# A change to a kernel

A Trainium2 kernel in raw Bass. Each change is traced through the code before it is run; then its result is given, and at the end why.

## The inputs

The reference program's inputs, by name, type and shape:

~~~text
L0_attn_x: float32 [1, 8192, 512]
L0_attn_wq: float32 [512, 512]
L0_attn_bq: float32 [512]
L0_attn_wk: float32 [512, 512]
L0_attn_bk: float32 [512]
L0_attn_wv: float32 [512, 512]
L0_attn_bv: float32 [512]
L0_attn_wbeta: float32 [512, 16]
L0_attn_bbeta: float32 [16]
L0_attn_wo: float32 [512, 512]
L0_attn_bo: float32 [512]
L0_attn_w1: float32 [512, 2048]
L0_attn_b1: float32 [2048]
L0_attn_w2: float32 [2048, 512]
L0_attn_b2: float32 [512]
L0_attn_ln1_scale: float32 [512]
L0_attn_ln2_scale: float32 [512]
L0_ffn_Win: float32 [512, 64]
L0_ffn_bin_: float32 [64]
L0_ffn_W1: float32 [64, 16]
L0_ffn_b1: float32 [64, 16]
L0_ffn_W2: float32 [64, 16]
L0_ffn_b2: float32 [64]
L0_ffn_Wout: float32 [64, 512]
L0_ffn_bout: float32 [512]
~~~

## The kernel

This version passes the check below. Parts that the changes do not touch are left out, as marked.

~~~python
from contextlib import ExitStack
import concourse.mybir as mybir
import numpy as np
F32 = mybir.dt.float32
F32R = mybir.dt.float32r
ALU = mybir.AluOpType
ACT = mybir.ActivationFunctionType
AX = mybir.AxisListType
P = 128
D = 512
NF = D // P
HEADS, HD = 16, 32
GROUPS = HEADS // 4
DFF = 2048
NM = DFF // P
TOK = 512
NB = TOK // P
SUP = 1024
CH = 32
NC = SUP // CH
NU = GROUPS * NC
TC = TOK // CH
TU = GROUPS * TC
P1, V1, K1, Q1, KT1 = range(5)
B2, P2, V2, K2, Q2 = range(5)
WIDE = 3 * CH
LN_EPS, RMS_EPS, NORM_EPS = 1e-5, 1e-6, 1e-6
SHORT = {"allow_slow_non_contiguous": True}
C_ID, C_GM, C_BD, C_EYE, C_POW, C_END = 0, 128, 192, 196, 228, 244
def shape_constants():
# ... lines 31 to 34 left out
    c[:, C_ID:C_GM] = np.eye(P)
    c[:, C_GM:C_GM + 32] = -1.0 * (j < i)
    c[:, C_GM + 32:C_BD] = j <= i
    c[:, C_BD:C_EYE] = (p // 32)[:, None] == np.arange(4)
    c[:, C_EYE:C_POW] = j == i
    c[:, C_POW:C_POW + 8] = -0.5
    c[:, C_POW + 8:C_END] = 0.5
    return c
PROJ = [("b", 0)] + [(k, g4) for g4 in range(GROUPS) for k in ("v", "q", "k")]
PROJ_AT = {kg: j for j, kg in enumerate(PROJ)}
KINDS = ("v", "q", "k")
H_BANK, X_BANK, WIN_BANK = (3, 4, 3, 5), (5, 4, 3, 4), 5
# ... lines 47 to 63 stand in the diff
    return slots
def macaron(nc, a, consts, out, x1_d, z_d, heads_d, beta_d, lt_d):
    T = a["L0_attn_x"].shape[1]
    NT, NS = T // TOK, T // SUP
    CHUNKS = NS * NC
    NBLK = T // P
    x_v = a["L0_attn_x"].rearrange("a (t b p) d -> (a t) p b d", b=NB, p=P)
    out_v = out.rearrange("a (t b p) d -> (a t) p b d", b=NB, p=P)
    x1_v = x1_d.rearrange("(t b p) d -> t p b d", b=NB, p=P)
# ... lines 73 to 76 left out
    def row(v, n):
        return v.rearrange("(o n) -> o n", o=1).broadcast_to([P, n])
    def flat(v):
        return v.rearrange("p u j -> p (u j)")
    def heads(b):
        return b.rearrange("p h j -> p (h j)")
    with ExitStack() as top:
        def sems(names):
            return [top.enter_context(nc.semaphore(n)) for n in names.split()]
        def sbuf(stack, name, shape, dt=F32):
            return stack.enter_context(nc.sbuf_tensor(name, shape, dt))
        bank = [top.enter_context(nc.psum_tensor(f"bank{i}", [P, 512], F32)) for i in range(8)]
        cst = sbuf(top, "cst", [P, C_END])
        win = sbuf(top, "win", [P, NF, P])
# ... lines 91 to 97 left out
        ident = cst[:, C_ID:C_GM]
        gmask = cst[:, C_GM:C_BD].rearrange("p (s i) -> p s i", s=2)
        bdmask = cst[:, C_BD:C_EYE]
        eye = cst[:, C_EYE:C_POW]
        neg_half, pos_half = cst[:, C_POW:C_POW + 4], cst[:, C_POW + 8:C_POW + 9]
        d_par, o_zb2, a_half, v_fold, done1, done2 = sems("d_par o_zb2 a_half v_fold done1 done2")
        PAR = 16 * 15
        d_x, d_x1, (p_win, p_wout) = sems("d_x0 d_x1"), sems("d_s0 d_s1"), sems("p_win p_wout")
        d_stage = sems(" ".join(f"d_stage{i}" for i in range(8)))
        STAGED2 = 32
        STAGED3 = [48] * 4 + [16] * 4
        with ExitStack() as st:
# ... lines 110 to 113 left out
            bs = sbuf(st, "bs", [P, TC, CH])
            bg1 = [sbuf(st, f"bg{i}", [P, TC, GROUPS]) for i in range(2)]
# ... lines 116 to 118 left out
            stage1 = [flat(b[:, n * TC:(n + 1) * TC, :]) for b in (kbuf, ltb) for n in range(GROUPS)]
            wp = {n: (sbuf(st, f"w{n}_hi", [P, NF, D], F32R), sbuf(st, f"w{n}_lo", [P, NF, D], F32R))
                  for n in KINDS}
            wbeta = rawk[:, 0:TC, :].rearrange("p (k x) c -> p k (x c)", k=NF)
# ... lines 123 to 141 left out
        d_beta, (d_w1,) = sems("d_beta0 d_beta1"), sems("d_w")
        d_hb = {k: sems(" ".join(f"d_hb_{k}{g}" for g in range(GROUPS))) for k in ("k", "vq", "gram")}
        SMALL1 = 16 * 9
        p_xt, p_ht, p_proj, p_gram = sems("p_xt p_ht p_proj p_gram")
        a_y0, a_y1, a_xT, a_hi, a_relu, a_ev, a_sq, a_bd, a_whi, a_wb = sems(
            "a_y0 a_y1 a_xT a_hi a_relu a_ev a_sq a_bd a_whi a_wb")
        v_bn0, v_ag0, v_nm0, v_xb, v_g, v_x1, v_bn1, v_ag1, v_nm1, v_ri, v_h, v_lo = sems(
            "v_bn0 v_ag0 v_nm0 v_xb v_g v_x1 v_bn1 v_ag1 v_nm1 v_ri v_h v_lo")
        v_bs, v_V, v_K, v_nrm, v_rn, v_kn, v_KT, v_kbT, v_lt, v_P, v_wbc, v_wb, v_wlo = sems(
            "v_bs v_V v_K v_nrm v_rn v_kn v_KT v_kbT v_lt v_P v_wbc v_wb v_wlo")
        o_z, o_rs0, o_rs1, o_ri, o_bg, o_pow, o_kb, o_bd = sems("o_z o_rs0 o_rs1 o_ri o_bg o_pow o_kb o_bd")
        def units(g4):
            return slice(g4 * TC, (g4 + 1) * TC)
        def product(e, o, lhs, rhs, first, last):
            e.matmul(o, lhs[0], rhs[0], start=first, stop=False)
            e.matmul(o, lhs[0], rhs[1], start=False, stop=False)
            return e.matmul(o, lhs[1], rhs[0], start=False, stop=last)
# ... lines 159 to 238 left out
        def pe_project(e):
            released = {}
            def bank_free(bk):
                if bk in released:
                    e.wait_ge(*released[bk])
# ... lines 244 to 274 left out
            def project(t, j):
                kind, g4 = PROJ[j]
# ... lines 277 to 342 left out
        def act_project(e):
            def norm0(t, b):
# ... lines 345 to 348 left out
                e.activation(Y[i][:, b, :], X[i][:, b, :], ACT.Identity, bias=nm1[0][:, b:b + 1],
                             scale=rs1[0][:, b:b + 1]).then_inc(a_y0, 1)
            def norm1(t, b):
# ... lines 352 to 355 left out
                e.activation(Y[i][:, b, :], X[i][:, b, :], ACT.Identity, bias=nm1[1][:, b:b + 1],
                             scale=rs1[1][:, b:b + 1]).then_inc(a_y1, 1)
# ... lines 358 to 362 left out
            def h_turned(t, f):
# ... lines 364 to 369 left out
                e.activation(hT1[0][:, f, :], bank[H_BANK[f]][:, :], ACT.Copy,
                             scale=ln1[:, f:f + 1]).then_inc(a_hi, 1)
            def relus(t, *hs):
                for h in hs:
# ... lines 374 to 379 left out
                    e.activation(relu1[h % 2][:, :], bank[WIN_BANK][:, :], ACT.Relu, bias=b1t[:, h:h + 1],
                                 scale=w1t[:, h:h + 1]).then_inc(a_relu, 1)
            def evict(t, j):
                kind, g4 = PROJ[j]
# ... lines 384 to 425 left out
            def spread(t, g4):
                for n in (4 * g4, 4 * g4 + 2):
                    k = n % 4
                    e.wait_ge(v_kbT, 4 * t + g4 + 1)
                    if 16 * t + n >= 4:
                        e.wait_ge(p_gram, 16 * t + n - 3)
                    for h in range(4):
                        m = e.activation(bdk[k][:, :, h, :], rawk[:, 4 * n:4 * n + 4, :], ACT.Copy,
                                         scale=bdmask[:, h:h + 1])
                    m.then_inc(a_bd, 1)
# ... lines 436 to 537 left out
        def dve_project(e):
# ... lines 539 to 642 left out
            def mask(t, n):
# ... lines 644 to 805 left out
        def pool_project(e):
            def deviation0(t):
                e.wait_ge(v_ag0, t + 1)
                e.tensor_scalar(rs1[0][:, :], mv1[0][:, :, 1], LN_EPS, None, ALU.add).then_inc(o_rs0, 1)
# ... lines 810 to 813 left out
            def deviation1(t):
# ... lines 815 to 817 left out
                e.tensor_scalar(rs1[1][:, :], mv1[1][:, :, 1], LN_EPS, None, ALU.add).then_inc(o_rs1, 1)
# ... lines 819 to 823 left out
            def betas(t):
# ... lines 825 to 828 left out
                e.tensor_copy(bg1[t % 2][:, :, :], bs[:, :, 0:GROUPS]).then_inc(o_bg, 1)
            def root(t, g4):
                e.wait_ge(v_nrm, 4 * t + g4 + 1)
                e.tensor_tensor(nrm[:, units(g4)], nrm[:, units(g4)], pos_half.broadcast_to([P, TC]),
                                ALU.pow).then_inc(o_pow, 1)
            def beta_k(t, g4):
# ... lines 835 to 837 left out
                e.tensor_tensor(kbuf[:, u, :], hb[:, K1, u, :],
                                bg1[t % 2][:, :, g4:g4 + 1].broadcast_to([P, TC, HD]), ALU.mult).then_inc(o_kb, 1)
            def spread(t, g4):
                for n in (4 * g4 + 1, 4 * g4 + 3):
                    e.wait_ge(v_kbT, 4 * t + g4 + 1)
                    if 16 * t + n >= 4:
                        e.wait_ge(p_gram, 16 * t + n - 3)
                    e.tensor_tensor(bdk[n % 4][:, :, :, :],
                                    rawk[:, 4 * n:4 * n + 4, :].unsqueeze(2).broadcast_to([P, 4, 4, CH]),
                                    bdmask.unsqueeze(1).unsqueeze(3).broadcast_to([P, 4, 4, CH]),
                                    ALU.mult).then_inc(o_bd, 1)
# ... lines 849 to 855 left out
            for t in range(NT):
# ... lines 857 to 862 left out
                if t:
                    spread(t - 1, 1)
                    beta_k(t - 1, 3)
                    spread(t - 1, 2)
                root(t, 0)
                beta_k(t, 0)
                if t:
                    spread(t - 1, 3)
# ... lines 871 to 877 left out
                spread(t, 0)
            beta_k(NT - 1, 2)
            root(NT - 1, 3)
            spread(NT - 1, 1)
            beta_k(NT - 1, 3)
            spread(NT - 1, 2)
            spread(NT - 1, 3)
        with ExitStack() as st:
            wo = sbuf(st, "wo_hi", [P, NF, D], F32R), sbuf(st, "wo_lo", [P, NF, D], F32R)
# ... lines 887 to 905 stand in the diff
            zb = [sbuf(st, f"zb{i}", [P, D]) for i in range(2)]
            stat2 = [sbuf(st, f"stat2{i}", [P, 6]) for i in range(2)]
            mv2 = [sbuf(st, f"mv2{i}", [P, 2]) for i in range(2)]
# ... lines 909 to 952 stand in the diff
                e.dma_start(bg2[i][:, :, :], beta_d[t]).then_inc(d_hd[i], 16)
            def load_x1(blk):
                i = blk % 2
                if blk >= 2:
                    e.wait_ge(a_y2, blk - 1)
                else:
                    e.wait_ge(v_wolo, 4)
                e.dma_start(x1b[i][:, :], x1_d[blk * P:(blk + 1) * P, :]).then_inc(d_x1b[i], 16)
            def store_z(blk):
                e.wait_ge(v_z, blk + 1)
                e.dma_start(z_d[blk * P:(blk + 1) * P, :], zb[blk % 2][:, :]).then_inc(d_z[blk % 2], 16)
            load_system(0)
            load_tile(0)
            for k in range(NF):
# ... lines 967 to 1088 stand in the diff
                e.wait_ge(p_turn, 8 * s + n + 1)
# ... lines 1090 to 1128 stand in the diff
                if blk >= 2:
                    e.wait_ge(d_z[i], 16 * (blk // 2))
                e.activation(zb[i][:, :], x1b[i][:, :], ACT.Identity, bias=nm2[i][:, 0:1],
                             scale=rs2[i][:, 0:1]).then_inc(a_y2, 1)
# ... lines 1133 to 1220 stand in the diff
                e.bn_stats(stat2[i][:, :], x1b[i][:, :]).then_inc(v_bn2, 1)
                e.wait_ge(v_bn2, blk + 1)
                if blk >= 2:
                    e.wait_ge(a_y2, blk - 1)
                e.bn_aggr(mv2[i][:, :], stat2[i][:, :]).then_inc(v_ag2, 1)
            def shift(blk):
                i = blk % 2
                e.wait_ge(o_rs2, 2 * blk + 2)
                e.scalar_tensor_tensor(nm2[i][:, :], mv2[i][:, 0:1], -1.0, rs2[i][:, :],
                                       ALU.mult, ALU.mult).then_inc(v_nm2, 1)
            def add_out(blk):
# ... lines 1232 to 1301 stand in the diff
                if blk >= 2:
                    e.wait_ge(a_y2, blk - 1)
                e.tensor_scalar(rs2[i][:, :], mv2[i][:, 1:2], LN_EPS, None, ALU.add).then_inc(o_rs2, 1)
                e.wait_ge(o_rs2, 2 * blk + 1)
                e.tensor_tensor(rs2[i][:, :], rs2[i][:, :], neg_half[:, 0:1], ALU.pow).then_inc(o_rs2, 1)
            def add_bo(blk):
                i = blk % 2
                e.wait_ge(a_y2, blk + 1)
# ... lines 1310 to 1340 stand in the diff
            b1m = sbuf(st, "b1m", [P, NM])
            ln2 = sbuf(st, "ln2", [P, NF])
            b2b = sbuf(st, "b2b", [P, D])
            hT3 = sbuf(st, "h2_hi", [P, NF, TOK], F32R), sbuf(st, "h2_lo", [P, NF, TOK], F32R)
            xT3 = sbuf(st, "x2T", [P, NF, TOK])
            Z = [sbuf(st, f"Z{i}", [P, NB, D]) for i in range(2)]
            H = sbuf(st, "H", [P, NB, D])
            gl = [sbuf(st, f"gl{i}", [P, TOK]) for i in range(2)]
            gh = [(sbuf(st, f"gh{i}", [P, TOK], F32R), sbuf(st, f"glo{i}", [P, TOK], F32R)) for i in range(2)]
# ... lines 1350 to 1356 left out
        stage3 = [xT3[:, f, :] for f in range(NF)] + [Z[1][:, b, :] for b in range(NB)]
        pieces3 = []
        for n in range(4):
            c = slice(n * D, (n + 1) * D)
            pieces3 += [(a["L0_attn_w1"][k * P:(k + 1) * P, c], w1[0][:, k, c], w1[1][:, k, c]) for k in range(NF)]
# ... lines 1362 to 1364 left out
        d_H, d_w3 = sems("d_H d_w3")
        SMALL3 = 16 * 3
        p_ht3, p_xt3, p_up, p_down = sems("p_ht3 p_xt3 p_up p_down")
        a_whi3, a_ss, a_hi3, a_xT3, a_gl, a_gh, a_y3, a_relu3 = sems(
            "a_whi3 a_ss a_hi3 a_xT3 a_gl a_gh a_y3 a_relu3")
        v_wlo3, v_ms, v_hs, v_lo3, v_gl, v_x2, v_bn3, v_ag3, v_nm3, v_g3, v_o = sems(
            "v_wlo3 v_ms v_hs v_lo3 v_gl v_x2 v_bn3 v_ag3 v_nm3 v_g3 v_o")
        o_ms, o_zx, o_sb, o_rs3, o_xb3 = sems("o_ms o_zx o_sb o_rs3 o_xb3")
        def sp_dense(e):
# ... lines 1374 to 1379 left out
            def load_x1(t):
                e.wait_ge(p_ht3, 4 * t + 4)
                if t:
                    e.wait_ge(p_xt3, 4 * t)
                e.dma_start(H[:, :, :], x1_v[t]).then_inc(d_H, 16)
# ... lines 1385 to 1395 left out
            for t in range(NT):
                load_x1(t)
# ... lines 1398 to 1404 left out
        def pe_dense(e):
            released = {}
            def bank_free(bk):
                if bk in released:
                    e.wait_ge(*released[bk])
# ... lines 1410 to 1494 left out
        def act_dense(e):
# ... lines 1496 to 1504 left out
            def h_turned(t, f):
# ... lines 1506 to 1511 left out
                e.activation(hT3[0][:, f, :], bank[6 + f % 2][:, :], ACT.Copy, scale=ln2[:, f:f + 1]).then_inc(a_hi3, 1)
# ... lines 1513 to 1522 left out
            def normalize(t, b):
                if b == 0:
                    e.wait_ge(v_nm3, t + 1)
                    if t + 1 < NT:
                        e.wait_ge(p_ht3, 4 * (t + 1) + 4)
                    e.wait_ge(o_zx, 4 * t + 4)
                e.activation(H[:, b, :], Z[t % 2][:, b, :], ACT.Identity, bias=nm3[:, b:b + 1],
                             scale=rs3[:, b:b + 1]).then_inc(a_y3, 1)
# ... lines 1531 to 1538 left out
            def relus(t, *hs):
                for h in hs:
# ... lines 1541 to 1544 left out
                    e.activation(relu3[h % 2][:, :], bank[6][:, :], ACT.Relu, bias=b1t[:, h:h + 1],
                                 scale=w1t[:, h:h + 1]).then_inc(a_relu3, 1)
# ... lines 1547 to 1586 left out
        def dve_dense(e):
# ... lines 1588 to 1619 left out
            def shift(t):
                e.wait_ge(o_rs3, 2 * t + 2)
                e.scalar_tensor_tensor(nm3[:, :], mv3[:, :, 0], -1.0, rs3[:, :], ALU.mult, ALU.mult).then_inc(v_nm3, 1)
# ... lines 1623 to 1683 left out
        def pool_dense(e):
# ... lines 1685 to 1697 left out
            def deviation(t):
                e.wait_ge(v_ag3, t + 1)
                if t:
                    e.wait_ge(a_y3, 4 * t)
                e.tensor_scalar(rs3[:, :], mv3[:, :, 1], LN_EPS, None, ALU.add).then_inc(o_rs3, 1)
                e.wait_ge(o_rs3, 2 * t + 1)
                e.tensor_tensor(rs3[:, :], rs3[:, :], neg_half, ALU.pow).then_inc(o_rs3, 1)
# ... lines 1705 to 1723 left out
        def _(e):
# ... lines 1725 to 1740 left out
        def _(e):
# ... lines 1742 to 1747 left out
        def _(e):
# ... lines 1749 to 1754 left out
        def _(e):
# ... lines 1756 to 1761 left out
        def _(e):
# ... lines 1763 to 1771 left out
def kernel(**inputs):
# ... lines 1773 to 1786 left out
    T = shape[1]
# ... lines 1788 to 1792 left out
    lt_d = nc.dram_tensor("lt_scratch", (T // SUP, P, GROUPS, NC, CH), f32).ap()
# ... lines 1794 to 1796 left out
~~~

## The check

Each version is built for the chip and then run in the instruction-level simulator with its race detector on. The run must end, and the outputs must be finite and agree with the reference within bounds. A version can fail by a data race, a semaphore race, a deadlock, NaN or inf, wrong values, a read of memory that it has not written, or a refusal by the build. The simulator fills memory that was never written with NaN and refuses most reads of bytes that still belong to an earlier tile. The race detector takes semaphore waits and drains, with what follows from them, as order. Queue order serves between TensorE's matmuls and transposes, except in the row-tile case below; on another engine it does not order a compute instruction's write after an earlier compute instruction's read, whatever the distance. It also counts as data races, when nothing orders them, two engines on one PSUM bank and 32-partition quadrant, reads included; two matmuls from different row tiles of one tiling mode into one bank and quadrant; and two Pool instructions in which different Q7 cores both read or both write the same 16 partitions, the cores being counted from each operand's start partition. A wait on an engine's compute instruction covers its earlier compute instructions. Most reads of SBUF or PSUM bytes last written under another tensor's name are refused, padding included.

## Change 1, to the kernel above

~~~diff
--- before.py
+++ after.py
@@ -47,17 +47,18 @@
 TURNS = (("h", 0), ("h", 1), ("x", 0), ("g", 0), ("h", 2), ("g", 1), ("x", 1), ("h", 3),
          ("g", 2), ("x", 2), ("g", 3), ("x", 3))
 def solver_slots():
-    dma, turn = 6144, 1024
-    steps = [("dma", 0, dma)] + [("turn", n, turn) for n in range(CH // 4)]
+    turn = 1024
+    steps = [("turn", n, turn) for n in range(CH // 4)]
     for j in range(1, CH - 1):
         w = 4 * (CH - 1 - j) * j + 64
         steps += [("mul", j, w), ("add", j, w)]
     steps += [("back", n, turn) for n in range(CH // 4)]
-    share = sum(w for _, _, w in steps) / (NC - 2)
+    halves = 2 * (NC - 4) - 2
+    share = sum(w for _, _, w in steps) / halves
     slots, credit, at = [[] for _ in range(2 * NC)], 0, 0
-    for half in range(2 * NC):
-        credit += share / 2
-        while at < len(steps) and (credit > 0 or half >= 2 * NC - 4):
+    for half in range(halves + 1):
+        credit += share
+        while at < len(steps) and (credit > 0 or half == halves):
             credit -= steps[at][2]
             slots[half].append(steps[at][:2])
             at += 1
@@ -887,19 +888,12 @@
             bo = sbuf(st, "bo", [P, D])
             hd = [sbuf(st, f"hd{i}", [P, 5, TU, CH]) for i in range(2)]
             bg2 = [sbuf(st, f"bg2{i}", [P, TC, GROUPS]) for i in range(2)]
-            lt = [sbuf(st, f"lt{i}", [P, NU, CH]) for i in range(2)]
-            sysb = sbuf(st, "sysb", [P, CH, 4, CH])
+            lt = [sbuf(st, f"lt{i}", [P, NU, CH]) for i in range(3)]
+            sysf = sbuf(st, "sysf", [P, CH * (P + 1)])
             tmp = sbuf(st, "tmp", [P, 4, 16 * 15])
-            bdn = [sbuf(st, f"bdn{i}", [P, 4, 4, CH]) for i in range(2)]
-            bdu = [sbuf(st, f"bdu{i}", [P, 4, 4, CH]) for i in range(3)]
-            bdr = [sbuf(st, f"bdr{i}", [P, 4, 4, CH]) for i in range(3)]
-            ur = [sbuf(st, f"ur{i}", [P, 4, 2, HD]) for i in range(2)]
-            op = [sbuf(st, f"op{i}", [P, 4, 2, HD]) for i in range(3)]
-            gt = [sbuf(st, f"gt{i}", [P, 4, CH]) for i in range(3)]
-            psi = [sbuf(st, f"psi{i}", [P, 4, HD]) for i in range(3)]
-            fi = [sbuf(st, f"fi{i}", [P, 4, HD]) for i in range(3)]
-            sT = [sbuf(st, f"sT{i}", [P, 4, HD]) for i in range(2)]
-            oT = [sbuf(st, f"oT{i}", [P, GROUPS, P]) for i in range(2)]
+            nR = [sbuf(st, f"nR{i}", [P, 4, GROUPS, CH]) for i in range(2)]
+            de = [sbuf(st, f"de{i}", [P, GROUPS, HD]) for i in range(2)]
+            sT = [sbuf(st, f"sT{i}", [P, GROUPS, HD]) for i in range(2)]
             oh = [(sbuf(st, f"oT_hi{i}", [P, GROUPS, P], F32R), sbuf(st, f"oT_lo{i}", [P, GROUPS, P], F32R))
                   for i in range(2)]
             x1b = [sbuf(st, f"x1b{i}", [P, D]) for i in range(2)]
@@ -909,44 +903,37 @@
             rs2 = [sbuf(st, f"rs2{i}", [P, 1]) for i in range(2)]
             nm2 = [sbuf(st, f"nm2{i}", [P, 1]) for i in range(2)]
         stage2 = [b[:, :] for b in x1b + zb]
+        sysb = sysf[:, 0:CH * P].rearrange("p (i h j) -> p i h j", i=CH, h=4)
+        diagonal = sysf[:, :].rearrange("p (i x) -> p i x", x=P + 1)[:, :, 0:P].rearrange(
+            "p i (h j) -> p i h j", h=4)[:, :, :, 0]
         SLOTS = solver_slots()
         SOLVES = 2 * (CH - 2)
-        UR, OUT_U, OUT_R = 4, 5, 1
-        OWN, STEP = 2, 4
-        DONE = 3 + STEP
+        B_WO, B_R, B_TURN, B_DELTA, B_STATE, B_OUT = 0, 1, 3, (4, 5), 6, (7, 2)
         (d_bo,) = sems("d_bo")
-        d_hd, d_lt, d_x1b, d_z = sems("d_hd0 d_hd1"), sems("d_lt0 d_lt1"), sems("d_xb0 d_xb1"), sems("d_z0 d_z1")
-        p_turn, p_back, p_prod, p_outr, p_outu, p_step, p_acr, p_wo = sems(
-            "p_turn p_back p_prod p_outr p_outu p_step p_acr p_wo")
-        a_wohi, a_sys, a_lt, a_bdn, a_op, a_y2, a_ohi = sems("a_wohi a_sys a_lt a_bdn a_op a_y2 a_ohi")
-        v_wolo, v_sol, v_ur, v_fi, v_gt, v_psi, v_state, v_oT, v_bn2, v_ag2, v_nm2, v_z = sems(
-            "v_wolo v_sol v_ur v_fi v_gt v_psi v_state v_oT v_bn2 v_ag2 v_nm2 v_z")
-        o_sol, o_B, o_bdr, o_bdu, o_rs2, o_yb, o_olo = sems("o_sol o_B o_bdr o_bdu o_rs2 o_yb o_olo")
-        def ready_block(c, lag):
-            blk, at = divmod(c - DONE - lag, 4)
-            return (blk, at) if 0 <= blk < NBLK else (None, at)
+        d_hd, d_lt, d_x1b, d_z = sems("d_hd0 d_hd1"), sems("d_lt0 d_lt1 d_lt2"), sems("d_xb0 d_xb1"), sems("d_z0 d_z1")
+        p_turn, p_back, p_R, p_delta, p_state, p_o, p_wo = sems("p_turn p_back p_R p_delta p_state p_o p_wo")
+        a_wohi, a_sys, a_lt, a_R, a_delta, a_state, a_y2, a_ohi = sems(
+            "a_wohi a_sys a_lt a_R a_delta a_state a_y2 a_ohi")
+        v_wolo, v_sol, v_olo, v_bn2, v_ag2, v_nm2, v_z = sems("v_wolo v_sol v_olo v_bn2 v_ag2 v_nm2 v_z")
+        o_s0, o_sol, o_B, o_rs2, o_yb = sems("o_s0 o_sol o_B o_rs2 o_yb")
         def solver_steps(c, half, *kinds):
             s = c // NC + 1
             if s >= NS:
                 return []
             return [(s, kind, n) for kind, n in SLOTS[2 * (c % NC) + half] if kind in kinds]
-        def unit(b, c, n):
-            return b.rearrange("p (g c) j -> p g c j", g=GROUPS)[:, :, c % n, :]
-        def wide(bk, n):
-            return bank[bk][:, n * WIDE:(n + 1) * WIDE].rearrange("p (s j) -> p s j", s=3)
-        def narrow(bk):
-            return bank[bk][:, 0:4 * WIDE].rearrange("p (g s j) -> p g s j", g=4, s=3)
+        def heads_at(c):
+            h, l = hd[(c // TC) % 2], lt[(c // NC) % 3]
+            return (lambda r, k, n: h[r, k, n * TC + c % TC, :]), (lambda r, n: l[r, n * NC + c % NC, :])
         def sp_delta(e):
             def load_system(s):
-                if s >= 2:
-                    e.wait_ge(a_bdn, (s - 1) * NC)
-                e.dma_start(lt[s % 2][:, :, :].rearrange("p (g c) i -> p g c i", g=GROUPS),
-                            lt_d[s]).then_inc(d_lt[s % 2], 16)
+                if s >= 3:
+                    e.wait_ge(p_delta, (s - 2) * NC)
+                e.dma_start(lt[s % 3][:, :, :].rearrange("p (g c) i -> p g c i", g=GROUPS),
+                            lt_d[s]).then_inc(d_lt[s % 3], 16)
             def load_tile(t):
                 i = t % 2
                 if t >= 2:
-                    e.wait_ge(p_outu, TC * (t - 1))
-                    e.wait_ge(v_gt, TC * (t - 1))
+                    e.wait_ge(p_o, TC // 4 * (t - 1))
                 e.dma_start(hd[i][:, P2:Q2 + 1, :, :], heads_d[t]).then_inc(d_hd[i], 16)
                 if t >= 2:
                     e.wait_ge(o_B, 4 * (t - 1))
@@ -967,122 +954,148 @@
                 e.dma_start(stage2[k], a["L0_attn_wo"][k * P:(k + 1) * P, :]).then_inc(d_stage[k], 16)
             e.dma_start(bo[:, :], row(a["L0_attn_bo"], D)).then_inc(d_bo, 16)
             load_tile(1)
-            for c in range(CHUNKS + STEP + 6):
-                blk, at = ready_block(c, -2)
-                if at == 0 and blk is not None:
-                    load_x1(blk)
-                blk, at = ready_block(c, 6)
-                if at == 0 and blk is not None:
-                    store_z(blk)
-                for half in range(2):
-                    for s, _, _ in solver_steps(c, half, "dma"):
-                        load_system(s)
-                if c % TC == 2 and c // TC >= 1 and c // TC + 1 < NT:
+            load_system(1)
+            load_x1(0)
+            for c in range(CHUNKS + 9):
+                blk, at = divmod(c, 4)
+                if at == 0 and c % NC == 0 and c // NC + 2 < NS:
+                    load_system(c // NC + 2)
+                if at == 1 and 0 <= blk - 2 < NBLK:
+                    store_z(blk - 2)
+                if at == 2 and c % TC == 2 and 1 <= c // TC < NT - 1:
                     load_tile(c // TC + 1)
+                if at == 3 and blk + 1 < NBLK:
+                    load_x1(blk + 1)
         def pe_delta(e):
             released = {}
             def bank_free(bk):
                 if bk in released:
                     e.wait_ge(*released[bk])
             def turn_system(s, n):
-                bk = 2 + n % 2
                 if n == 0:
-                    e.wait_ge(d_lt[s % 2], 16 * (s // 2 + 1))
-                bank_free(bk)
+                    e.wait_ge(d_lt[s % 3], 16 * (s // 3 + 1))
+                bank_free(B_TURN)
                 for i in range(4):
-                    m = e.transpose(bank[bk][:, i * P:(i + 1) * P], lt[s % 2][:, :, 4 * n + i], ident)
+                    m = e.transpose(bank[B_TURN][:, i * P:(i + 1) * P], lt[s % 3][:, :, 4 * n + i], ident)
                 m.then_inc(p_turn, 1)
-                released[bk] = a_sys, 8 * s + n + 1
+                released[B_TURN] = a_sys, 8 * s + n + 1
             def turn_back(s, n):
-                bk = 2 + n % 2
                 if n == 0:
                     e.wait_ge(v_sol, SOLVES * (s + 1))
-                    if s == 0:
-                        e.wait_ge(o_sol, SOLVES)
-                bank_free(bk)
+                    e.wait_ge(o_sol, (SOLVES + 1) * (s + 1))
+                bank_free(B_TURN)
                 for i in range(4):
-                    m = e.transpose(bank[bk][:, i * P:(i + 1) * P],
+                    m = e.transpose(bank[B_TURN][:, i * P:(i + 1) * P],
                                     sysb[:, 4 * n + i, :, :].rearrange("p h j -> p (h j)"), ident)
                 m.then_inc(p_back, 1)
-                released[bk] = a_lt, 8 * s + n + 1
+                released[B_TURN] = a_lt, 8 * s + n + 1
             def solver(c, half):
                 for s, kind, n in solver_steps(c, half, "turn", "back"):
                     if kind == "turn":
                         turn_system(s, n)
                     else:
                         turn_back(s, n)
-            def products(c):
-                k, h = c % 2, hd[(c // TC) % 2]
-                e.wait_ge(a_bdn, c + 1)
-                bank_free(UR)
-                e.wait_ge(o_B, 4 * (c // TC) + 4)
-                for n in range(4):
-                    m = e.matmul(wide(UR, n), heads(bdn[k][:, n, :, :]), h[:, V2:Q2 + 1, n * TC + c % TC, :],
-                                 start=True, stop=True)
-                m.then_inc(p_prod, 1)
-                released[UR] = v_ur, c + 1
-            def within(c):
-                k, h = c % 3, hd[(c // TC) % 2]
-                e.wait_ge(o_bdr, c + 1)
-                bank_free(OUT_R)
-                for n in range(4):
-                    m = e.matmul(wide(OUT_R, n), heads(bdr[k][:, n, :, :]), h[:, B2:V2 + 1, n * TC + c % TC, :],
-                                 start=True, stop=True)
-                m.then_inc(p_outr, 1)
-                released[OUT_R] = v_gt, c + 1
-                e.wait_ge(o_bdu, c + 1)
-                bank_free(OUT_U)
-                for n in range(4):
-                    m = e.matmul(wide(OUT_U, n), heads(bdu[k][:, n, :, :]), h[:, B2:V2 + 1, n * TC + c % TC, :],
-                                 start=True, stop=True)
-                m.then_inc(p_outu, 1)
-                released[OUT_U] = a_op, c + 1
-            def tiles(bk, lhsT, rhs):
-                for n in range(4):
+            def tiles(out, lhsT, rhs, first):
+                for n in range(GROUPS):
                     for h in range(4):
                         r = slice(32 * h, 32 * h + 32)
-                        m = e.matmul(bank[bk][r, n * 32:(n + 1) * 32], lhsT[r, n, :], rhs[r, n, :],
-                                     start=True, stop=True)
+                        m = e.matmul(out[r, n, :], lhsT(r, n), rhs(r, n), start=first and n == 0, stop=True,
+                                     skip_group_check=True)
                 return m
-            def step(c):
-                e.wait_ge(v_fi, c + 1)
-                e.wait_ge(v_state, c + 1)
-                tiles(6, fi[c % 3], sT[c % 2]).then_inc(p_step, 1)
-            def across(c):
-                e.wait_ge(v_gt, c + 1)
-                bank_free(7)
-                tiles(7, sT[c % 2], gt[c % 3]).then_inc(p_acr, 1)
-                released[7] = v_oT, c + 1
-            def out_product(blk, f):
+            def place(bk, c):
+                return bank[bk][:, c % 4 * P:(c % 4 + 1) * P].rearrange("p (n d) -> p n d", n=GROUPS)
+            def key_product(c):
+                unit, system = heads_at(c)
+                if c % 4 == 0:
+                    s, t = c // NC, c // TC
+                    e.wait_ge(a_lt, 8 * s + 8)
+                    e.wait_ge(d_hd[t % 2], 32 * (t // 2 + 1))
+                    bank_free(B_R)
+                m = tiles(place(B_R, c), lambda r, n: unit(r, K2, n), system, c % 4 == 0)
+                if c % 4 == 3:
+                    m.then_inc(p_R, 1)
+                    released[B_R] = a_R, c // 4 + 1
+            def value_product(c):
+                unit, system = heads_at(c)
+                bk = B_DELTA[(c // 4) % 2]
+                if c % 4 == 0:
+                    bank_free(bk)
+                    released[bk] = a_delta, c + 4
+                tiles(place(bk, c), system, lambda r, n: unit(r, V2, n), c % 4 == 0)
+            def delta(c):
+                e.wait_ge(a_R, c // 4 + 1)
+                if c:
+                    e.wait_ge(a_state, c)
+                else:
+                    e.wait_ge(o_s0, 1)
+                tiles(place(B_DELTA[(c // 4) % 2], c), lambda r, n: nR[(c // 4) % 2][r, c % 4, n, :],
+                      lambda r, n: sT[c % 2][r, n, :], False).then_inc(p_delta, 1)
+            def state(c):
+                unit, _ = heads_at(c)
+                e.wait_ge(a_delta, c + 1)
+                e.wait_ge(o_B, 4 * (c // TC) + 4)
+                tiles(place(B_STATE, 0), lambda r, n: unit(r, B2, n), lambda r, n: de[c % 2][r, n, :],
+                      c == 0).then_inc(p_state, 1)
+            def outputs(c):
+                bk = B_OUT[(c // 4) % 2]
+                return bank[bk][:, :].rearrange("p (n t) -> p n t", n=GROUPS)[:, :, c % 4 * CH:(c % 4 + 1) * CH]
+            def out_state(c):
+                unit, _ = heads_at(c)
+                bk = B_OUT[(c // 4) % 2]
+                if c % 4 == 0:
+                    bank_free(bk)
+                    released[bk] = v_olo, c // 4 + 1
+                tiles(outputs(c), lambda r, n: sT[c % 2][r, n, :], lambda r, n: unit(r, Q2, n), c % 4 == 0)
+            def out_delta(c):
+                unit, _ = heads_at(c)
+                m = tiles(outputs(c), lambda r, n: de[c % 2][r, n, :], lambda r, n: unit(r, P2, n), False)
+                if c % 4 == 3:
+                    m.then_inc(p_o, 1)
+            def out_product(blk, third):
                 i = blk % 2
-                if f == 0:
-                    e.wait_ge(o_olo, blk + 1)
-                    bank_free(0)
-                m = product(e, bank[0][:, :], (oh[i][0][:, f, :], oh[i][1][:, f, :]),
-                            (wo[0][:, f, :], wo[1][:, f, :]), f == 0, f == NF - 1)
-                if f == NF - 1:
+                if third == 0:
+                    e.wait_ge(v_olo, blk + 1)
+                    bank_free(B_WO)
+                    if blk == 0:
+                        e.wait_ge(v_wolo, 4)
+                for k in range(4 * third, 4 * third + 4):
+                    f, (x, y) = k // 3, ((0, 0), (0, 1), (1, 0))[k % 3]
+                    m = e.matmul(bank[B_WO][:, :], oh[i][x][:, f, :], wo[y][:, f, :], start=k == 0, stop=k == 11)
+                if third == 2:
                     m.then_inc(p_wo, 1)
-                    released[0] = v_z, blk + 1
+                    released[B_WO] = v_z, blk + 1
             e.wait_ge(done1, 5)
             for n in range(CH // 4):
                 turn_system(0, n)
             for n in range(CH // 4):
                 turn_back(0, n)
-            e.wait_ge(v_wolo, 4)
-            for c in range(CHUNKS + STEP + 6):
-                own, past = 0 <= c - OWN < CHUNKS, 0 <= c - STEP < CHUNKS
-                if past:
-                    step(c - STEP)
+            for c in range(4):
+                key_product(c)
+            for c in range(4):
+                value_product(c)
+            for c in range(CHUNKS + 4):
+                blk, at = divmod(c, 4)
+                nxt = 4 * blk + 4
+                more = nxt < CHUNKS
                 if c < CHUNKS:
-                    products(c)
-                if past:
-                    across(c - STEP)
-                if own:
-                    within(c - OWN)
-                blk, f = ready_block(c, 2)
-                if blk is not None:
-                    out_product(blk, f)
+                    delta(c)
+                    out_state(c)
+                if at == 0 and more:
+                    key_product(nxt)
+                    key_product(nxt + 1)
+                if at and blk:
+                    out_product(blk - 1, at - 1)
                 solver(c, 0)
+                if c < CHUNKS:
+                    state(c)
+                    out_delta(c)
+                if at == 0 and more:
+                    key_product(nxt + 2)
+                    key_product(nxt + 3)
+                elif more:
+                    value_product(nxt + at - 1)
+                    if at == 3:
+                        value_product(nxt + 3)
                 solver(c, 1)
         def act_delta(e):
             def system_in(s, n):
@@ -1090,39 +1103,36 @@
                 if s:
                     e.wait_ge(p_back, 8 * s)
                 e.activation(sysb[:, 4 * n:4 * n + 4, :, :].rearrange("p i h j -> p (i h j)"),
-                             bank[2 + n % 2][:, :], ACT.Copy).then_inc(a_sys, 1)
+                             bank[B_TURN][:, :], ACT.Copy).then_inc(a_sys, 1)
             def system_out(s, n):
                 e.wait_ge(p_back, 8 * s + n + 1)
-                e.activation(lt[s % 2][:, :, 4 * n:4 * n + 4].rearrange("p u i -> p i u"),
-                             bank[2 + n % 2][:, :].rearrange("p (i u) -> p i u", i=4), ACT.Copy).then_inc(a_lt, 1)
+                e.activation(lt[s % 3][:, :, 4 * n:4 * n + 4].rearrange("p u i -> p i u"),
+                             bank[B_TURN][:, :].rearrange("p (i u) -> p i u", i=4), ACT.Copy).then_inc(a_lt, 1)
             def solver(c, half):
                 for s, kind, n in solver_steps(c, half, "turn", "back"):
                     if kind == "turn":
                         system_in(s, n)
                     else:
                         system_out(s, n)
-            def spread(c):
-                s, k = c // NC, c % 2
-                e.wait_ge(a_lt, 8 * s + 8)
-                if c >= 2:
-                    e.wait_ge(p_prod, c - 1)
-                src = unit(lt[s % 2][:, :, :], c, NC)
-                for h in range(4):
-                    m = e.activation(bdn[k][:, :, h, :], src, ACT.Copy, scale=bdmask[:, h:h + 1])
-                m.then_inc(a_bdn, 1)
-            def outputs(c):
-                r = c % 3
-                e.wait_ge(p_outu, c + 1)
-                if c >= 3:
-                    e.wait_ge(v_oT, c - 2)
-                    e.wait_ge(v_psi, c - 2)
-                e.activation(op[r][:, :, :, :], narrow(OUT_U)[:, :, B2:P2 + 1, :], ACT.Copy).then_inc(a_op, 1)
+            def keys(blk):
+                e.wait_ge(p_R, blk + 1)
+                if blk >= 2:
+                    e.wait_ge(p_delta, 4 * (blk - 1))
+                e.activation(nR[blk % 2][:, :, :, :].rearrange("p c n j -> p (c n j)"), bank[B_R][:, :],
+                             ACT.Copy, scale=-1.0).then_inc(a_R, 1)
+            def delta(c):
+                e.wait_ge(p_delta, c + 1)
+                e.activation(heads(de[c % 2][:, :, :]), bank[B_DELTA[(c // 4) % 2]][:, c % 4 * P:(c % 4 + 1) * P],
+                             ACT.Copy).then_inc(a_delta, 1)
+            def state(c):
+                e.wait_ge(p_state, c + 1)
+                e.activation(heads(sT[(c + 1) % 2][:, :, :]), bank[B_STATE][:, 0:P], ACT.Copy).then_inc(a_state, 1)
             def high(blk):
                 i = blk % 2
-                e.wait_ge(v_oT, 4 * blk + 4)
+                e.wait_ge(p_o, blk + 1)
                 if blk >= 2:
                     e.wait_ge(p_wo, blk - 1)
-                e.activation(oh[i][0][:, :, :], oT[i][:, :, :], ACT.Copy).then_inc(a_ohi, 1)
+                e.activation(heads(oh[i][0][:, :, :]), bank[B_OUT[i]][:, :], ACT.Copy).then_inc(a_ohi, 1)
             def normalize(blk):
                 i = blk % 2
                 e.wait_ge(v_nm2, blk + 1)
@@ -1133,88 +1143,51 @@
             e.wait_ge(done1, 5)
             for n in range(CH // 4):
                 system_in(0, n)
-            for n in range(CH // 4):
-                system_out(0, n)
             for k in range(NF):
                 e.wait_ge(d_stage[k], STAGED2 + 16)
                 e.activation(wo[0][:, k, :], stage2[k], ACT.Copy).then_inc(a_wohi, 1)
-            spread(0)
-            for c in range(CHUNKS + STEP + 6):
-                if c + 1 < CHUNKS:
-                    spread(c + 1)
+            for n in range(CH // 4):
+                system_out(0, n)
+            keys(0)
+            for c in range(CHUNKS + 4):
+                blk, at = divmod(c, 4)
+                if c < CHUNKS:
+                    delta(c)
+                if at == 0 and blk:
+                    high(blk - 1)
+                if at == 1 and 4 * blk + 4 < CHUNKS:
+                    keys(blk + 1)
                 solver(c, 0)
-                if 0 <= c - OWN < CHUNKS:
-                    outputs(c - OWN)
-                blk, at = ready_block(c, 0)
-                if at == 0 and blk is not None:
-                    high(blk)
+                if c < CHUNKS:
+                    state(c)
+                if at == 2 and blk < NBLK:
+                    normalize(blk)
                 solver(c, 1)
-                blk, at = ready_block(c, -2)
-                if at == 2 and blk is not None:
-                    normalize(blk)
         def dve_delta(e):
-            N = sysb[:, :, :, :].rearrange("p i h j -> p h i j")
+            N = sysb.rearrange("p i h j -> p h i j")
             def solve(s, kind, j):
-                hs = slice(0, 4) if s else slice(0, 3)
-                nh, rows, n = hs.stop, CH - 1 - j, SOLVES * s + 2 * (j - 1)
-                tt = tmp[:, :, 0:rows * j].rearrange("p h (i k) -> p h i k", i=rows)
+                rows, n = CH - 1 - j, SOLVES * s + 2 * (j - 1)
+                tt = tmp[:, 0:3, 0:rows * j].rearrange("p h (i k) -> p h i k", i=rows)
                 if kind == "mul":
                     if j == 1:
                         e.wait_ge(a_sys, 8 * s + 8)
                     else:
                         e.wait_ge(v_sol, n)
-                    e.tensor_tensor(tt[:, hs], N[:, hs, j + 1:CH, j:j + 1].broadcast_to([P, nh, rows, j]),
-                                    N[:, hs, j:j + 1, 0:j].broadcast_to([P, nh, rows, j]),
+                    e.tensor_tensor(tt, N[:, 0:3, j + 1:CH, j:j + 1].broadcast_to([P, 3, rows, j]),
+                                    N[:, 0:3, j:j + 1, 0:j].broadcast_to([P, 3, rows, j]),
                                     ALU.mult).then_inc(v_sol, 1)
                 else:
                     e.wait_ge(v_sol, n + 1)
-                    e.tensor_tensor(N[:, hs, j + 1:CH, 0:j], N[:, hs, j + 1:CH, 0:j], tt[:, hs],
+                    e.tensor_tensor(N[:, 0:3, j + 1:CH, 0:j], N[:, 0:3, j + 1:CH, 0:j], tt,
                                     ALU.add).then_inc(v_sol, 1)
             def solver(c, half):
                 for s, kind, j in solver_steps(c, half, "mul", "add"):
                     solve(s, kind, j)
-            def add_products(c):
-                k, h = c % 2, hd[(c // TC) % 2]
-                e.wait_ge(p_prod, c + 1)
-                if c >= 2:
-                    e.wait_ge(o_bdu, c - 1)
-                e.tensor_tensor(ur[k][:, :, :, :], narrow(UR)[:, :, 0:2, :],
-                                h[:, V2:K2 + 1, :, :].rearrange("p s (g c) j -> p g s c j", g=GROUPS)[:, :, :, c % TC, :],
-                                ALU.add).then_inc(v_ur, 1)
-            def transition(c):
-                r, h = c % 3, hd[(c // TC) % 2]
-                pr = narrow(OUT_R)
-                e.wait_ge(p_outr, c + 1)
-                if c >= 3:
-                    e.wait_ge(p_step, c - 2)
-                e.tensor_tensor(fi[r][:, :, :], eye.unsqueeze(1).broadcast_to([P, 4, HD]), pr[:, :, B2, :],
-                                ALU.subtract).then_inc(v_fi, 1)
-                if c >= 3:
-                    e.wait_ge(p_acr, c - 2)
-                e.tensor_tensor(gt[r][:, :, :], unit(h[:, Q2, :, :], c, TC), pr[:, :, P2, :],
-                                ALU.subtract).then_inc(v_gt, 1)
-            def turn_psi(c):
-                r = c % 3
-                e.wait_ge(a_op, c + 1)
-                if c >= 3:
-                    e.wait_ge(v_state, c - 1)
-                e.transpose(psi[r][:, :, :], op[r][:, :, B2, :]).then_inc(v_psi, 1)
-            def new_state(c):
-                k = c % 2
-                e.wait_ge(p_step, c + 1)
-                e.wait_ge(v_psi, c + 1)
-                if c:
-                    e.wait_ge(p_acr, c)
-                e.tensor_tensor(sT[1 - k][:, :, :], bank[6][:, 0:P].rearrange("p (g d) -> p g d", g=4),
-                                psi[c % 3][:, :, :], ALU.add).then_inc(v_state, 1)
-            def add_across(c):
-                i = (c // 4) % 2
-                e.wait_ge(p_acr, c + 1)
-                if c % 4 == 0 and c >= 8:
-                    e.wait_ge(o_olo, c // 4 - 1)
-                e.tensor_tensor(oT[i][:, :, (c % 4) * CH:(c % 4 + 1) * CH],
-                                bank[7][:, 0:P].rearrange("p (g d) -> p g d", g=4), op[c % 3][:, :, P2, :],
-                                ALU.add).then_inc(v_oT, 1)
+            def low(blk):
+                i = blk % 2
+                e.wait_ge(a_ohi, blk + 1)
+                e.tensor_tensor(heads(oh[i][1][:, :, :]), bank[B_OUT[i]][:, :], heads(oh[i][0][:, :, :]),
+                                ALU.subtract).then_inc(v_olo, 1)
             def statistics(blk):
                 i = blk % 2
                 e.wait_ge(d_x1b[i], 16 * (blk // 2 + 1))
@@ -1232,70 +1205,54 @@
                 i = blk % 2
                 e.wait_ge(p_wo, blk + 1)
                 e.wait_ge(o_yb, blk + 1)
-                e.tensor_tensor(zb[i][:, :], bank[0][:, :], zb[i][:, :], ALU.add).then_inc(v_z, 1)
+                e.tensor_tensor(zb[i][:, :], bank[B_WO][:, :], zb[i][:, :], ALU.add).then_inc(v_z, 1)
             e.wait_ge(done1, 5)
-            e.memset(sT[0][:, :, :], 0.0).then_inc(v_state, 1)
             for j in range(1, CH - 1):
                 solve(0, "mul", j)
                 solve(0, "add", j)
             for k in range(NF):
                 e.wait_ge(a_wohi, k + 1)
                 e.tensor_tensor(wo[1][:, k, :], stage2[k], wo[0][:, k, :], ALU.subtract).then_inc(v_wolo, 1)
-            for c in range(CHUNKS + STEP + 6):
-                own, past = 0 <= c - OWN < CHUNKS, 0 <= c - STEP < CHUNKS
-                if past:
-                    new_state(c - STEP)
-                if c < CHUNKS:
-                    add_products(c)
-                blk, at = ready_block(c, 6)
-                if at == 0 and blk is not None:
-                    add_out(blk)
+            for c in range(CHUNKS + 8):
+                blk, at = divmod(c, 4)
+                if at == 0 and 0 <= blk - 2 < NBLK:
+                    add_out(blk - 2)
+                if at == 0 and 0 <= blk - 1 < NBLK:
+                    low(blk - 1)
                 solver(c, 0)
-                if own:
-                    transition(c - OWN)
-                if past:
-                    add_across(c - STEP)
+                if at == 1 and blk < NBLK:
+                    statistics(blk)
+                if at == 2 and blk < NBLK:
+                    shift(blk)
                 solver(c, 1)
-                if own:
-                    turn_psi(c - OWN)
-                blk, at = ready_block(c, -2)
-                if at == 1 and blk is not None:
-                    statistics(blk)
-                elif at == 2 and blk is not None:
-                    shift(blk)
+            add_out(NBLK - 1)
         def pool_delta(e):
-            def solve0(j):
-                rows = CH - 1 - j
+            def solve(s, kind, j):
+                rows, n = CH - 1 - j, (SOLVES + 1) * s + 2 * j - 1
                 N = sysb[:, :, 3, :]
                 tt = tmp[:, 3, 0:rows * j].rearrange("p (i k) -> p i k", i=rows)
-                if j == 1:
-                    e.wait_ge(a_sys, 8)
+                if kind == "mul":
+                    if j == 1:
+                        e.wait_ge(a_sys, 8 * s + 8)
+                        e.memset(diagonal, 1.0).then_inc(o_sol, 1)
+                    else:
+                        e.wait_ge(o_sol, n)
+                    e.tensor_tensor(tt, N[:, j + 1:CH, j:j + 1].broadcast_to([P, rows, j]),
+                                    N[:, j:j + 1, 0:j].broadcast_to([P, rows, j]), ALU.mult).then_inc(o_sol, 1)
                 else:
-                    e.wait_ge(o_sol, 2 * (j - 1))
-                e.tensor_tensor(tt, N[:, j + 1:CH, j:j + 1].broadcast_to([P, rows, j]),
-                                N[:, j:j + 1, 0:j].broadcast_to([P, rows, j]), ALU.mult).then_inc(o_sol, 1)
-                e.wait_ge(o_sol, 2 * j - 1)
-                e.tensor_tensor(N[:, j + 1:CH, 0:j], N[:, j + 1:CH, 0:j], tt, ALU.add).then_inc(o_sol, 1)
+                    e.wait_ge(o_sol, n + 1)
+                    e.tensor_tensor(N[:, j + 1:CH, 0:j], N[:, j + 1:CH, 0:j], tt, ALU.add).then_inc(o_sol, 1)
+            def solver(c, half):
+                for s, kind, j in solver_steps(c, half, "mul", "add"):
+                    solve(s, kind, j)
             def scale_keys(t, g4):
                 i, u = t % 2, units(g4)
                 if g4 == 0:
                     e.wait_ge(d_hd[i], 32 * (t // 2 + 1))
                     if t >= 2:
-                        e.wait_ge(p_outu, TC * (t - 1))
+                        e.wait_ge(p_o, TC // 4 * (t - 1))
                 e.tensor_tensor(hd[i][:, B2, u, :], hd[i][:, K2, u, :],
                                 bg2[i][:, :, g4:g4 + 1].broadcast_to([P, TC, HD]), ALU.mult).then_inc(o_B, 1)
-            def spread(c):
-                k, r3 = c % 2, c % 3
-                e.wait_ge(v_ur, c + 1)
-                mask = bdmask.unsqueeze(1).unsqueeze(3).broadcast_to([P, 4, 4, CH])
-                if c >= 3:
-                    e.wait_ge(p_outr, c - 2)
-                e.tensor_tensor(bdr[r3][:, :, :, :], ur[k][:, :, 1, :].unsqueeze(2).broadcast_to([P, 4, 4, CH]),
-                                mask, ALU.mult).then_inc(o_bdr, 1)
-                if c >= 3:
-                    e.wait_ge(p_outu, c - 2)
-                e.tensor_tensor(bdu[r3][:, :, :, :], ur[k][:, :, 0, :].unsqueeze(2).broadcast_to([P, 4, 4, CH]),
-                                mask, ALU.mult).then_inc(o_bdu, 1)
             def deviation(blk):
                 i = blk % 2
                 e.wait_ge(v_ag2, blk + 1)
@@ -1310,31 +1267,24 @@
                 if blk == 0:
                     e.wait_ge(d_bo, 16)
                 e.tensor_tensor(zb[i][:, :], zb[i][:, :], bo[:, :], ALU.add).then_inc(o_yb, 1)
-            def low(blk):
-                i = blk % 2
-                e.wait_ge(a_ohi, blk + 1)
-                if blk >= 2:
-                    e.wait_ge(p_wo, blk - 1)
-                e.tensor_tensor(oh[i][1][:, :, :], oT[i][:, :, :], oh[i][0][:, :, :], ALU.subtract).then_inc(o_olo, 1)
             e.wait_ge(done1, 5)
+            e.memset(sT[0][:, :, :], 0.0).then_inc(o_s0, 1)
             for j in range(1, CH - 1):
-                solve0(j)
+                solve(0, "mul", j)
+                solve(0, "add", j)
             for g4 in range(GROUPS):
                 scale_keys(0, g4)
-            for c in range(CHUNKS + STEP + 6):
-                if c < CHUNKS:
-                    spread(c)
-                blk, at = ready_block(c, 0)
-                if at == 0 and blk is not None:
-                    low(blk)
+            for c in range(CHUNKS):
+                blk, at = divmod(c, 4)
+                solver(c, 0)
+                if at == 1:
+                    deviation(blk)
+                elif at == 3:
+                    add_bo(blk)
                 nxt = c // TC + 1
                 if nxt < NT and c % TC in (9, 10, 13, 14):
                     scale_keys(nxt, (9, 10, 13, 14).index(c % TC))
-                blk, at = ready_block(c, -2)
-                if at == 1 and blk is not None:
-                    deviation(blk)
-                elif at == 3 and blk is not None:
-                    add_bo(blk)
+                solver(c, 1)
         with ExitStack() as st:
             w1 = sbuf(st, "w1_hi", [P, NF, DFF], F32R), sbuf(st, "w1_lo", [P, NF, DFF], F32R)
             w2 = sbuf(st, "w2_hi", [P, NM, D], F32R), sbuf(st, "w2_lo", [P, NM, D], F32R)
~~~

### Trace

1. Hunks in order.
 - `solver_slots`: no "dma" step, and `halves = 2*(NC-4)-2 = 54`.
 - Buffers: the block-diagonal buffers go. `lt` x3, `sysf`, `nR`, `de` and `sT` stay or arrive.
 - Banks: WO 0, R 1, TURN 3, DELTA 4/5, STATE 6, OUT 7/2. New semaphores `p_R p_delta p_state p_o a_R a_delta a_state v_olo o_s0`.
 - SP: `load_system`, `load_tile` and loop `range(CHUNKS + 9)`.
 - PE: tiled 32x32 products, `out_product` by thirds, loop to `CHUNKS + 4`.
 - ACT: `keys`, `delta`, `state`, `high`.
 - DVE: three solver heads always, `low`, loop to `CHUNKS + 8`, then a trailing `add_out(NBLK - 1)`.
 - Pool: the fourth head for every system, a diagonal memset, the `sT[0]` memset.

2. Algebra. `lt` as lhsT gives N, and the diagonal ones make it T. `key_product` gives K^T T^T, so nR is its negative. `delta` adds nR^T S to T V, giving U - R S. `state` adds B^T delta, and the output is S^T Q + delta^T P. The removed code formed S - B^T R S + B^T U and S^T(Q - R^T P) + U^T P. These are the same values.

3. Diagonal view. `sysf` with row length 129, taking column 32h of row i, lands on 129i + 32h = 128i + 32h + i, which is `sysb[i,h,i]`. The largest address is 31*129 + 96 = 4095, inside 4128. Does the memset cross DVE's solve? DVE touches rows j+1.. in columns up to j, and row j in columns below j, never i = j. It follows `a_sys >= 8s+8`. Per system Pool posts 1 + 60 increments, and `turn_back` waits `(SOLVES + 1)*(s+1)`. For j = 1 the add waits 2, and for j = 2 the mul waits 3. The counts agree.

4. Written bits. Row slice h of input always writes quadrant h of output, so no two row tiles share a bank and quadrant. `start=first and n == 0` clears bank x quadrant h once. The Trainium skill's PSUM page says first_mm clears the bank's bits on the quadrants written and that clear bits mean overwrite, so n = 1..3 and later chunks overwrite first and then accumulate. In bank 6 only c = 0 starts, and the state accumulates from there, as intended. In banks 7/2, `out_state(c)` overwrites its 32 columns and `out_delta(c)` adds to them.

5. Bank handover.
 - DELTA: `value_product(nxt)` at c = 4blk+1 needs `a_delta >= 4blk`, the last read of block blk-1. ACT meanwhile reads the other bank. `delta(c)` waits `a_state >= c`, which covers ACT's earlier delta read.
 - STATE: `state(c+1)` waits `a_delta >= c+2`, after ACT's `state(c)`.
 - R: block blk+1 waits `a_R >= blk+1`.
 - OUT: `low` reads after `a_ohi`, so ACT and DVE do not overlap. PE's block blk+1 waits `v_olo >= blk`.
 - TURN: each piece waits for the previous ACT copy.

6. SBUF reuse. `de[c%2]` is rewritten after `p_delta >= c+1`, which PE issues after `state(c-2)` and `out_delta(c-2)`. `sT[(c+1)%2]` is rewritten after `p_state >= c+1`, behind the reads of chunk c-1. `nR` is rewritten by `keys(blk)` after `p_delta >= 4*(blk-1)`, the end of block blk-2. `lt[s%3]` is reloaded after `p_delta >= (s-2)*NC`. `hd` reload waits `p_o >= 4*(t-1)`.

7. Could the order deadlock? PE's half-0 pieces at c need ACT's half-0 pieces, which follow ACT `delta(c)`, fed earlier by PE. At at = 1 ACT's `keys(blk+1)` needs `key_product(nxt+3)`, issued by PE at the previous c. Solver slots end at half 54, c = 27, half 0; `key_product(32)` comes at c = 28 and waits `a_lt`. No cycle appears. On SP, `store_z(blk-2)` comes at 4blk+1 and `normalize(blk)` waits for it at 4blk+2, which is consistent.

8. DVE tail. `CHUNKS = NS*NC = T/32` and `NBLK = T/128`, so CHUNKS = 4*NBLK. The loop is `for c in range(CHUNKS + 8)` with `if at == 0 and 0 <= blk - 2 < NBLK: add_out(blk - 2)`. The first trip with a hit is c = 8, `add_out(0)`. A middle one is c = 4m+8, `add_out(m)`. At c = CHUNKS + 4, blk = NBLK+1 and at = 0, so `add_out(NBLK - 1)` runs. That c is inside the range, whose last value is CHUNKS + 7. After the loop the code calls `add_out(NBLK - 1)` again.

9. What does the second call meet? Its waits are `p_wo >= NBLK` and `o_yb >= NBLK`, both already met by the first call. It then performs `zb[i] = bank[B_WO] + zb[i]` with `.then_inc(v_z, 1)`. SP's `store_z(NBLK - 1)` at c = CHUNKS + 5 waits `v_z >= NBLK`, which the first call satisfies, and starts a DMA reading `zb[i]`. The second call waits on no `d_z`, so its write to `zb[i]` and the store's read are unordered. Further, the second call reads `zb[i]` that DVE itself has just written, with no wait on `v_z`. The VectorE page of the Trainium skill says the DRAIN does not make a same-engine read after write safe. One more pair lacks order.

10. Could a condition skip one of the two calls? Neither depends on anything but NBLK >= 1. The `add_out` lines shown have no guard. The duplicate is therefore emitted on every build. The product would also be added twice in `zb`, though the stored value depends on timing.

11. Remaining places. `out_product(NBLK-1, 0..2)` falls at c = CHUNKS+1..3, inside PE's `CHUNKS + 4`. ACT's `high(NBLK-1)` is at c = CHUNKS, and `low` likewise. Pool's loop ends at CHUNKS with all `add_bo` issued. The `low` operands are one PSUM and one SBUF input, which is legal. Buffers shrink on balance, so no sum is needed.

12. Weighing. The solver, tiled products and bank rotation all close. The repeated `add_out(NBLK - 1)` is certain: an unordered write of `zb` against the last z store and against the preceding DVE write. The race detector should be met before any comparison of values. Wrong values in the last 128 tokens come second. The forecast is a data race.

Verdict before the run: it fails with a data race (chance of passing: 4 in 100).

### Result

The version failed with a data race.

~~~text
RaceCondition: Single-core race (core 0)
READ(zb1) without proper synchronization with prior op WRITE(zb1) which is DVE instruction #2582, but this READ is only synchronized with DVE instructions through #2581.
Prior Instruction I-13778 : DVE TensorTensor wait:S[o_yb]>=64 out=[dt.float32@zb1_set:[[512, 128], [1, 512]]] in=[dt.float32@bank0_set:[[512, 128], [1, 512]], dt.float32@zb1_set:[[512, 128], [1, 512]]] op=AluOpType.add  update:S[v_z]++1
Current Instruction I-13781 : DVE TensorTensor wait:S[o_yb]>=64 out=[dt.float32@zb1_set:[[512, 128], [1, 512]]] in=[dt.float32@bank0_set:[[512, 128], [1, 512]], dt.float32@zb1_set:[[512, 128], [1, 512]]] op=AluOpType.add  update:S[v_z]++1
~~~

## Trying a fix

Steps 8 and 9 found this fault: I-13778 is the loop's `add_out(NBLK - 1)` and I-13781 the trailing call, both waiting `o_yb` for 64, so NBLK is 64 and `zb1` is its buffer. A wait would still add the product twice; one call must go.

~~~diff
--- before.py
+++ after.py
@@ -1226,5 +1226,4 @@
                     shift(blk)
                 solver(c, 1)
-            add_out(NBLK - 1)
         def pool_delta(e):
             def solve(s, kind, j):
~~~

With the trailing call gone, each block gets one `add_out`, the last at c = CHUNKS + 4, and `v_z` ends at NBLK, which `store_z(NBLK - 1)` and the bank release count on. No wait needs a further increment. The risk is a fault that the race hid, in the last z store, the dense phase or the final values; the traced counts and handovers make that unlikely. Chance of passing: 92 in 100.

The patched version passed the check.

The run confirms that one `add_out(NBLK - 1)` is enough; the patched version was not run on a chip. The patch cures the fault: the repeated addition itself is gone, no wait is added, and nothing of the change is given up. Cutting the loop to `range(CHUNKS + 4)` and keeping the call after it would also leave one call; no run tested that.

## Why change 1 failed

The deciding rule is the check's: only semaphore waits and drains, with what follows from them, order one DVE instruction's read after another's write. Before the change, `ready_block(c, 6)` reached the last block on the last trip, c = CHUNKS + 9, and no call followed the loop.

A chip would be at risk too. The Trainium skill's VectorE page reports stale data where a DVE op reads what the previous DVE op wrote with no semaphore between them, though for a scalar operand and for a read of the written tile's tail, not for a read of the whole tile as here. The code also lets `store_z(NBLK - 1)` start once the first add brings `v_z` to NBLK, unordered with the second write, so a doubly added product may be stored (not run).

The trace in hindsight. The forecast was right, and steps 8 and 9 decided it; both hold. Recounted: 31*129 + 96 = 4095, 60 solver increments plus one memset, `store_z` at CHUNKS + 5, all correct. One sentence of step 10 is false: "The `add_out` lines shown have no guard." The call in the loop stands under the guard that step 8 quotes. That guard holds at c = CHUNKS + 4, so the conclusion stands. One sentence of step 7 is false as well: "Solver slots end at half 54, c = 27, half 0". The 54 shares credited by half 53 make up the whole sum, so the last piece falls at half 53, c = 26, half 1, and half 54 stays empty. That is still before c = 28, so the conclusion of step 7 stands too. The race with the store, found in step 9, was not reported, and the patched version lacks it because the second write is gone. Its pass also settles the doubts over the tiled accumulation, bank rotation, diagonal memset and deadlock, for the simulator only.

To carry over. When a loop's bound and guard are rewritten and a call for the last block follows the loop, evaluate the guard at the last trips to see whether the final block was already handled, then check whether a repeat is meant at all and, if it is, whether a wait or a drain orders it after the first call.
